# A change to a kernel

A Trainium2 kernel in raw Bass. Each change is traced through the code before it is run; then its result is given, and at the end why.

## The inputs

From the reference program:

~~~python
kernel_name = 'mk_conv_attn_hybrid_d2_conv_nchw128_r4_6133c3'
~~~

The reference program's inputs, by name, type and shape:

~~~text
x: float32 [16, 32, 56, 56]
L0_conv_w2: float32 [32, 32, 1, 3]
L0_conv_p6w: float32 [1, 32, 7, 1]
L0_conv_w7: float32 [32, 1, 1, 5]
L0_conv_w8: float32 [32, 1, 5, 5]
L0_conv_p9w: float32 [1, 1, 7, 32]
L1_attn_Wq: float32 [32, 32]
L1_attn_bq: float32 [32]
L1_attn_Wk: float32 [32, 32]
L1_attn_bk: float32 [32]
L1_attn_Wv: float32 [32, 32]
L1_attn_bv: float32 [32]
L1_ffn_router_w: float32 [32, 8]
L1_ffn_router_b: float32 [8]
L1_ffn_expert_w: float32 [8, 32, 32]
L1_ffn_expert_b: float32 [8, 32]
~~~

## The kernel

This version passes the check below. Parts that the changes do not touch are left out, as marked.

~~~python
import math
from contextlib import ExitStack
from typing import NamedTuple
import numpy as np
import concourse.bass as bass
from concourse import mybir
F32 = mybir.dt.float32
F16 = mybir.dt.float16
ALU = mybir.AluOpType
ACT = mybir.ActivationFunctionType
AX = mybir.AxisListType
N, C, H, W = 16, 32, 56, 56
P = 128
G = P // C
NG = N // G
T = H * W
TILE = 448
NT = T // TILE
TR = TILE // W
# ... lines 20 to 25 stand in the diff
XLEN = (H + 2 * XTOP) * XW + 12
XS_LEN = XLEN - 2 * (G - 1)
YW, YTOP, YLEFT = W + 4, 3, 2
# ... lines 29 to 35 stand in the diff
    ident16: object
    rev: object
    wv: object
    wv0: object
# ... lines 40 to 46 left out
    w_step: object
    w_ready: object
    sums_in: object
    res_in: object
# ... lines 51 to 57 stand in the diff
def newton_rsqrt(link, eng, r, v, t):
    link(eng.tensor_tensor(t, r, r, ALU.mult))
    link(eng.tensor_tensor(t, t, v, ALU.mult))
    link(eng.tensor_scalar(t, t, -0.5, 1.5, ALU.mult, ALU.add))
    return link(eng.tensor_tensor(r, r, t, ALU.mult))
def build_program(nc, x, wts, out):
    def scratch(name, shape, dt):
        return nc.dram_tensor(name, shape, dt, kind="Internal").ap()
# ... lines 66 to 73 stand in the diff
    }
    prepare(nc, x, wts, scr)
# ... lines 76 to 82 left out
    def sb(name, shape, dt=F32):
        return ctx.enter_context(nc.sbuf_tensor("fi_" + name, shape, dt))
# ... lines 85 to 90 left out
def prepare(nc, x, wts, scr):
    with ExitStack() as ctx:
        def sb(name, shape, dt=F32):
            return ctx.enter_context(nc.sbuf_tensor("sb_" + name, shape, dt))
# ... lines 95 to 99 left out
        ident16 = sb("ident16", [P, P], F16)
# ... lines 101 to 110 left out
        wqk0 = sb("wqk0", [C, 2, C])
# ... lines 112 to 118 stand in the diff
        TT = sb("TT", [P, 2, 4 * G, P])
        stacks = sb("stacks", [P, G * XS_LEN])
        XS = stacks[:].rearrange("p (n l) -> p n l", n=G)
# ... lines 122 to 142 stand in the diff
        gsb, gT = sb("gsb", [P, G * P]), sb("gT", [P, G * P])
# ... lines 144 to 147 left out
        psT = ps("psT", [P, 2, 512])
        psG = ps("psG", [P, 512])
        psQ = ps("psQ", [P, 3, 512])
# ... lines 151 to 154 left out
        (w_in, w_zero, w_dve, w_pe, x_in, xi_used, t2_zero, xp_ready, stat_var, stat_std, conv3_full, conv5_full,
         q_full, t2_ready, t_full, t_free, gram_done, lhs10_ready, x1_ready, tok_out, tk_in, tm_cen, tm_sq,
         tm_var, tm_std, taps_done, gram_out, gram_sum, xh_ready, y_high, res_ready, res_out, val_ready, val_out, y16_ready, k_full, ks_ready, ks_out,
         u_hi, u_ready, us_out, order) = map(sem, names.split())
# ... lines 159 to 161 left out
        tok_g = scr["tokens"].rearrange("(g n) p f -> g p n f", n=G)
# ... lines 163 to 172 stand in the diff
        def steps(step):
# ... lines 174 to 184 left out
        def _(sp):
            def load(g):
                sp.dma_start(XI, x_g[bass.ds(g, 1)].rearrange("a p t -> (a p) t")).then_inc(x_in, 16)
# ... lines 188 to 206 left out
            def fill_stacks2(g, h):
                a, z = (0, YS_CUT) if h == 0 else (YS_CUT, YS_LEN)
                sp.wait_ge(t2_ready, g * NT + (3 if h == 0 else NT))
# ... lines 210 to 221 stand in the diff
                    for n in range(G):
                        store_stacks(m, n, own[n])
                    return
# ... lines 225 to 233 stand in the diff
                    fill_stacks(0, 1)
# ... lines 235 to 254 stand in the diff
        @block.tensor
        def _(pe):
            def conv3(g, i):
                if i in (0, 3):
                    pe.wait_ge(xs_in[i // 3], (g + 1) * STRIPS)
                if i >= 2:
                    pe.wait_ge(t2_ready, g * NT + i - 1)
                for j in range(2):
                    for n in range(G):
                        last = nc.tensor.matmul(psA[C * n:C * n + C, i % 2, 0:TILE], lhs2[:, j, :],
                                                xrows(XS[:, n], XTOP + TR * i, XLEFT - 1 + j),
                                                start=(j == 0), stop=(j == 1))
                last.then_inc(conv3_full, 1)
            def turn_stack(g, n, h):
                for k in HALVES[h]:
                    u = turned_set(n, h, k)
                    if u >= 2:
                        pe.wait_ge(t_free, g * TSETS + u - 1)
                    for q in range(G):
                        a = (XTOP + 2 * (G * k + q)) * XW
                        last = nc.tensor.transpose(psT[0:GR, u % 2, q * P:(q + 1) * P], XS[:, n, a:a + GR], ident[:])
                    last.then_inc(t_full, 1)
            def correlate(g, n, h):
                place = (h * G + n) % 2
                pe.wait_ge(t_free, g * TSETS + turned_set(n, h, HALVES[h][-1]) + 1)
                for i in range(G * len(HALVES[h])):
                    q = i % G
                    last = nc.tensor.matmul(psG[C * q:C * q + C, n * P:(n + 1) * P], TT[0:GR, place, i, 0:C],
                                            TT[0:GR, place, i, :], start=(h == 0 and n == 0 and i < G),
                                            stop=(h == 1 and n == G - 1 and i >= G * (len(HALVES[h]) - 1)))
                    if i == G * len(HALVES[h]) - 1:
                        last.then_inc(gram_done, 1)
            def conv5(g, i, taps=range(7), beside=()):
                if i >= 2:
                    pe.wait_ge(x1_ready, g * NT + i - 1)
                for j in taps:
                    if j == 5 and i in (0, 2):
                        pe.wait_ge(t2s_in[i // 2], (g + 1) * STRIPS)
                    for n in range(G):
                        o = psA[C * n:C * n + C, (NT + i) % 2, 0:TILE]
                        if j < 5:
                            w, v = lhs8[:, j, :], xrows(XS[:, n], TR * i + 2 * j, 2)
                        else:
                            w, v = lhs10[:, j - 5, n, :], yrows(T2S[:, n], TR * i + YTOP * (6 - j), YLEFT)
                        last = nc.tensor.matmul(o, w, v, start=(j == 0), stop=(j == 6))
                    if j == 6:
                        last.then_inc(conv5_full, 1)
                    if j - taps[0] < len(beside):
                        part, *args = beside[j - taps[0]]
                        part(*args)
            def mix(g):
                for i in range(2):
                    pe.wait_ge(gram_out, g * 2 + i + 1)
                    nc.tensor.matmul(psT[:, i], adder[:], (gsb, gT)[i][:], start=True, stop=True).then_inc(gram_sum, 1)
            def turn_output(g):
                pe.wait_ge(x1_ready, g * NT + NT)
                for k in range(NT):
                    u = G * NT + k
                    pe.wait_ge(t_free, g * TSETS + u - 1)
                    for q in range(min(G, NC - G * k)):
# ... lines 315 to 345 stand in the diff
                if not new:
# ... lines 347 to 383 stand in the diff
            pe.wait_ge(w_dve, 1)
# ... lines 385 to 388 left out
        def _(act):
            def to_t2(g, i):
                act.wait_ge(conv3_full, g * NT + i + 1)
                nc.scalar.activation(yrows(T2[:], YTOP + TR * i, YLEFT),
                                     psA[:, i % 2, 0:TILE].rearrange("p (r w) -> p r w", w=W),
                                     ACT.Copy).then_inc(t2_ready, 1)
            def turned(g, n, h, part=slice(None)):
                place = (h * G + n) % 2
                if h * G + n >= 2:
                    act.wait_ge(gram_done, g * 2 * G + h * G + n - 1)
                for k in HALVES[h][part]:
                    u = turned_set(n, h, k)
                    a = G * (k - HALVES[h][0])
# ... lines 402 to 431 stand in the diff
                if old and not new:
                    for n in range(G + 1):
                        if n < G:
                            squares(m, n, own[n])
                            deviations(m, n)
                        if n >= 1:
                            keys(m, n - 1, own[n - 1])
# ... lines 439 to 504 stand in the diff
            act.wait_ge(stat_var, 1)
            nc.scalar.activation(rs[:], var[:], ACT.Sqrt).then_inc(stat_std, 1)
# ... lines 507 to 533 stand in the diff
                done[0] += 1
                return ins.then_inc(order, 1)
            def settled():
                dve.wait_ge(order, base[0] + done[0])
            def link(ins):
                mark(ins)
                settled()
# ... lines 541 to 560 left out
                    last = nc.vector.tensor_copy(wqkT4[:, i, s, :], wqkT[:, i, :])
# ... lines 562 to 572 stand in the diff
            def statistics(g):
                dve.wait_ge(x_in, g * 16 + 16)
                for i in range(NT):
                    last = nc.vector.bn_stats(stats[:, i, :], XI[:, i * TILE:(i + 1) * TILE])
# ... lines 577 to 579 left out
                nc.vector.tensor_scalar(var[:], mv[:, 1:2], GN_EPS, None, ALU.add).then_inc(stat_var, 1)
            def normalise(g):
# ... lines 582 to 584 left out
                nc.vector.tensor_scalar(xrows(Xp[:], XTOP, XLEFT, H), xi3, mv[:, 0:1], rs[:],
                                        ALU.subtract, ALU.mult).then_inc(xp_ready, 1)
            def taps5(rows):
                for i in rows:
                    link(nc.vector.scalar_tensor_tensor(out=x3, in0=xrows(Xp[:], 2 * i, 10, H), scalar=w8e[:, i:i + 1],
# ... lines 590 to 606 stand in the diff
                nc.vector.tensor_scalar(lvar[:], lvar[:], 1.0 / C, LN_EPS, ALU.mult, ALU.add).then_inc(tm_var, 1)
                dve.wait_ge(tm_std, r + 1)
# ... lines 609 to 630 stand in the diff
                    if i < 4:
                        link(last)
                    else:
                        last.then_inc(taps_done, 1)
# ... lines 635 to 648 left out
            def step(g, new, old, more):
# ... lines 650 to 653 left out
                def add(tiles):
                    for i in tiles:
# ... lines 656 to 662 stand in the diff
                            scale(m, n, own[n])
                            low_parts(m, n, own[n])
# ... lines 665 to 667 left out
                if new:
                    dve.wait_ge(xp_ready, g + 1)
                    if old:
                        dve.wait_ge(t_full, g * TSETS)
                    nc.vector.scalar_tensor_tensor(out=x3, in0=xrows(Xp[:], 0, 10, H), scalar=w8e[:, 0:1], in1=xi3,
                                                   op0=ALU.mult, op1=ALU.add).then_inc(xi_used, 1)
                    dve.wait_ge(xi_used, g + 1)
                    inside, end = YTOP * YW + YLEFT, (YTOP + H - 1) * YW + YLEFT + W
                    nc.vector.memset(T2[:, 0:inside], 0.0)
                    nc.vector.memset(T2[:, inside + W:inside + W + (H - 1) * YW].rearrange(
# ... lines 678 to 731 stand in the diff
                    assert done[0] == (ORDER if old else ORDER_0), done[0]
# ... lines 733 to 737 left out
def attend(nc, wts, scr, fin):
    with ExitStack() as ctx:
        def sb(name, shape, dt=F32):
            return ctx.enter_context(nc.sbuf_tensor("at_" + name, shape, dt))
# ... lines 742 to 745 left out
        B = 3
        HALF = P // 2
# ... lines 748 to 757 left out
        LEAD = 32
# ... lines 759 to 765 stand in the diff
        O = sb("O", [P, B, T])
        PR = sb("PR", [P, PRS, 2, TILE])
        PL = sb("PL", [P, PARTS, TILE])
# ... lines 769 to 772 left out
        mrow = sb("mrow", [PC, 2, 2, P], F16)
        ident = sb("ident", [P, P])
        psS = ps("psS", [P, 2, 2, 512])
# ... lines 776 to 783 stand in the diff
        LC = NF - (PARTS - 1) * PC
# ... lines 785 to 825 left out
        def _(sp):
# ... lines 827 to 834 stand in the diff
                    sp.dma_start(dst, src).then_inc(k_in[b], 16)
            def max_rows(n, p):
                sp.wait_ge(mrow_ready, n * PARTS + p + 1)
                at = (n * PARTS + p) % 2
                for h in range(2):
                    row = US[C * (2 * h + 1):C * (2 * h + 1) + 1, n % B]
                    if p < PARTS - 1:
                        a = PC * P * p
                        sp.dma_start(row[:, a:a + PC * P].rearrange("a (k c) -> a k c", k=PC),
                                     mrow[:, at, h]).then_inc(m_in, 16)
                    else:
                        a = PC * P * p
                        sp.dma_start(row[:, a:TF].rearrange("a (k c) -> a k c", k=LC),
                                     mrow[1:LC + 1, at, h]).then_inc(m_in, 16)
                        sp.dma_start(row[:, TF:T], mrow[0:1, at, h, 0:HALF]).then_inc(m_in, 16)
            def store(n):
                sp.wait_ge(o_ready, n * NT + NT)
# ... lines 852 to 887 left out
        def _(pe):
            def half_scores(n, p):
                b, at = n % B, half_slot(n, p)
                if at >= 2:
                    pe.wait_ge(p_ready, at - 1)
# ... lines 893 to 895 left out
                last.then_inc(s_full, 1)
            def scores(n, s, i):
                b, at, (t, c) = n % B, slot(n, s, i), divmod(2 * s + i, NF // 2)
                if i == 0 and s % PSTEPS == 0:
                    pe.wait_ge(m_in, rows_in(n, s // PSTEPS))
                if at >= 2:
                    pe.wait_ge(p_ready, at - 1)
                for k in range(2):
                    last = nc.tensor.matmul(psS[:, at % 2, k, 0:TILE], KS[:, b, (2 * c + k) * P:(2 * c + k + 1) * P],
                                            US[:, b, t * TILE:(t + 1) * TILE], start=True, stop=True)
                last.then_inc(s_full, 1)
            def maxima(m, i):
# ... lines 908 to 913 stand in the diff
                    c, t = unit(2 * i + j)
                    u = (US, UH)[j][HALF * j:HALF * j + HALF, b]
                    k = KS[HALF * j:HALF * j + HALF, b]
# ... lines 917 to 924 left out
                    last.then_inc(x_full, 1)
                for part in turns_at(m, i):
                    turn_max(*part)
            def turn_max(m, p):
                at = turn_place(m, p)
                pe.wait_ge(x_done, at - 2)
# ... lines 931 to 1001 left out
        def _(pool):
# ... lines 1003 to 1006 left out
            def finish_weights():
# ... lines 1008 to 1010 left out
                nc.gpsimd.tensor_tensor(fin.wz[:], fin.wz[:], fin.wz0[:], ALU.subtract).then_inc(fin.w_step, 1)
# ... lines 1012 to 1017 left out
                nc.gpsimd.tensor_tensor(fin.wz16[P // 2:P], fin.wz[P // 2:P], fin.wz16[P // 2:P],
                                        ALU.subtract).then_inc(fin.w_ready, 1)
            def rows(m, p):
                k = m * PARTS + p
                h, a = chunks_of(p), k % 2
                pool.wait_ge(x_done, turn_place(m, p) + 1)
                if p == PARTS - 1:
                    pool.wait_ge(halves_done, m + 1)
                if k >= 2:
                    pool.wait_ge(m_in, rows_in(*divmod(k - 2, PARTS)))
# ... lines 1028 to 1037 stand in the diff
        def _(dve):
            def maxima(m, i):
                at = place(m, i)
                for p in range(PARTS):
                    if m >= 1 and i == p * PC * NT // 2:
                        dve.wait_ge(negm_ready, turned_parts(m - 1, p))
                for j in range(2):
                    c, t = unit(2 * i + j)
                    dve.wait_ge(x_full, at + j + 1)
                    o = XE[:, t:t + 1] if c == NF else XM[:, t, c:c + 1]
                    nc.vector.tensor_reduce(o, psX[:, (at + j) % 3, 0:TILE], AX.X, ALU.max).then_inc(x_done, 1)
# ... lines 1049 to 1052 left out
            def max_parts(m, p):
                dve.wait_ge(x_done, place(m, last_pair(p)) + 2)
# ... lines 1055 to 1077 left out
def finish(nc, scr, out, fin):
    with ExitStack() as ctx:
        def sb(name, shape, dt=F32):
            return ctx.enter_context(nc.sbuf_tensor("fi_" + name, shape, dt))
# ... lines 1082 to 1087 left out
        KSETS = 4
        QSETS = -(-NC // G)
        EC = E * C
        ident, ident16, rev, wv, wz16, SUMS, RES = fin.ident, fin.ident16, fin.rev, fin.wv, fin.wz16, fin.SUMS, fin.RES
# ... lines 1092 to 1097 left out
        XH, SQ = sb("XH", [P, NC, C]), sb("SQ", [P, NC, C])
# ... lines 1099 to 1160 left out
        def _(pe):
# ... lines 1162 to 1209 left out
            def step(n, c, r):
# ... lines 1211 to 1213 left out
                new = not isinstance(n, int) or n < N
                more = not isinstance(n, int) or n + 1 < N
# ... lines 1216 to 1304 left out
        def _(dve):
# ... lines 1306 to 1312 left out
            def link(ins):
                mark(ins)
                settled()
# ... lines 1316 to 1340 left out
            def step(n, c, r):
                b = c % 2
                new = not isinstance(n, int) or n < N
# ... lines 1344 to 1451 left out
~~~

## The check

Each version is built for the chip and then run in the instruction-level simulator with its race detector on. The run must end, and the outputs must be finite and agree with the reference within bounds. A version can fail by a data race, a semaphore race, a deadlock, NaN or inf, wrong values, a read of memory that it has not written, or a refusal by the build. The simulator fills memory that was never written with NaN and refuses most reads of bytes that still belong to an earlier tile.

## Change 1, to the kernel above

~~~diff
--- before.py
+++ after.py
@@ -20,6 +20,8 @@
 NC = -(-T // P)
 LAST = T - (NC - 1) * P
 NP = NC // 2
+JC = NP + 1
+TQ = JC * P
 E = 8
 GN_EPS, LN_EPS = 1e-5, 1e-5
 XW, XTOP, XLEFT = W + 6, 4, 6
@@ -29,7 +31,7 @@
 YLEN = (H + 2 * YTOP) * YW + 8
 YS_LEN = (H + YTOP) * YW + 4
 GR = 2 * XW
-ORDER_0, ORDER = 15, 55
+ORDER_0, ORDER = 15, 51
 ORDER_F = 29
 class Ahead(NamedTuple):
     ident: object
@@ -51,7 +53,9 @@
 class Places(NamedTuple):
     TK: object
     XH: object
+    XR: object
     Y16: object
+    Y: object
     US: object
     SQ: object
     KS: object
@@ -66,8 +70,8 @@
     scr = {
         "res": scratch("residual", (N, P, NC * C), F32),
         "val": scratch("values", (N, P, NC * C), F32),
-        "ks": scratch("key_stacks", (N, P, T), F16),
-        "us": scratch("query_stacks", (N, P, T), F16),
+        "ks": scratch("key_stacks", (N, P, TQ), F16),
+        "us": scratch("query_stacks", (N, P, TQ), F16),
         "sums": scratch("sums", (N, P, T), F32),
         "tokens": scratch("tokens", (N, P, NC * C), F32),
         "ident": wts["ident"],
@@ -112,7 +116,7 @@
         wqkT = sb("wqkT", [C, 2, C])
         wqkT4 = sb("wqkT4", [C, 2, G, C])
         mfull = sb("mfull", [P, P])
-        mstack = sb("mstack", [P, P], F16)
+        mhi, mlo = sb("mhi", [P, P], F16), sb("mlo", [P, P], F16)
         X1 = sb("X1", [P, NC * P])
         Xp = sb("Xp", [P, XLEN])
         T2 = sb("T2", [P, YLEN])
@@ -122,21 +126,24 @@
         stacks2 = sb("stacks2", [P, G * YS_LEN])
         T2S = stacks2[:].rearrange("p (n l) -> p n l", n=G)
         XI = T2[:, 0:T]
-        TM = stacks2[:, 0:G * NC * C]
-        def token_places(tk, xh, yu, ks):
-            return Places(tk, xh, yu.rearrange("p (k s c) -> p k s c", k=NC, s=G), yu[:, 0:T],
+        YS_CUT = 23 * YW
+        TM = stacks2[:, YS_CUT:YS_CUT + 2 * NC * C].rearrange("p (n k c) -> p n k c", n=2, k=NC)
+        def token_places(tk, xh, y16, us, ks):
+            xr = xh.rearrange("p (r j c) -> p r j c", r=2, c=C)
+            y = y16.rearrange("p (j r s c) -> p r j s c", r=2, s=2, c=C)
+            return Places(tk, xh[:, 0:NC * C].rearrange("p (k c) -> p k c", c=C), xr, y16, y, us,
                           ks[:, 0:2 * NC * C].bitcast(F32).rearrange("p (k c) -> p k c", c=C), ks)
-        TK, XH = sb("TK", [P, NC, C]), sb("XH", [P, NC, C])
-        YU, KS = sb("YU", [P, NC * P], F16), sb("KS", [P, T], F16)
-        first = token_places(TK[:], XH[:], YU[:], KS[:])
-        own = [first]
-        size = NC * C + NC * P // 2 + T // 2
+        TK, XH = sb("TK", [P, 2, NC, C]), sb("XH", [P, 2 * JC * C])
+        Y16, US, KS = sb("Y16", [P, TQ], F16), sb("US", [P, TQ], F16), sb("KS", [P, TQ], F16)
+        first = [token_places(TK[:, n % 2], XH[:], Y16[:], US[:], KS[:]) for n in range(G)]
+        own = [first[0]]
+        XH_LEN = 2 * JC * C
+        size = XH_LEN + 3 * TQ // 2
         for n in range(1, G):
             v = stacks[:, (n - 1) * size:n * size]
-            own.append(token_places(TM[:, n * NC * C:(n + 1) * NC * C].rearrange("p (k c) -> p k c", c=C),
-                                    v[:, 0:NC * C].rearrange("p (k c) -> p k c", c=C),
-                                    v[:, NC * C:NC * C + NC * P // 2].bitcast(F16),
-                                    v[:, NC * C + NC * P // 2:size].bitcast(F16)))
+            f16 = [v[:, XH_LEN + i * TQ // 2:XH_LEN + (i + 1) * TQ // 2].bitcast(F16) for i in range(3)]
+            own.append(token_places(TK[:, n] if n < 2 else TM[:, n - 2],
+                                    v[:, 0:XH_LEN], *f16))
         stats = sb("stats", [P, NT, 6])
         mv = sb("mv", [P, 2])
         var, rs, tmp1 = sb("var", [P, 1]), sb("rs", [P, 1]), sb("tmp1", [P, 1])
@@ -163,10 +170,10 @@
         def image(name, r):
             return scr[name][bass.ds(r, 1)].rearrange("a p f -> (a p) f")
         NW = 14
-        KSETS = 4
+        KSETS, QSETS, QTILE = 2, 4, TQ // 4
         TSETS = G * NT + NT
         HALVES = (range(0, 3), range(3, NT))
-        XS_CUT, YS_CUT = 32 * XW, 23 * YW
+        XS_CUT = 32 * XW
         STRIPS = 16 * G * G
         HG = G // 2
         STRIP_ORDER = [p for k in range(G) for j in range(HG) for p in ((j, (HG + j + k) % G), (HG + j, (j + k) % G))]
@@ -210,12 +217,17 @@
                 for n, s in STRIP_ORDER:
                     sp.dma_start(T2S[C * s:C * s + C, n, a:z],
                                  T2[C * n:C * n + C, YW * s + a:YW * s + z]).then_inc(t2s_in[h], 16)
-            def store_stacks(m, n, z=first):
+            def store_keys(m, n, z):
                 r = m * G + n
-                sp.wait_ge(ks_ready, m * G * KSETS + (n + 1) * KSETS)
+                sp.wait_ge(ks_ready, (r + 1) * KSETS)
                 sp.dma_start(image("ks", r), z.KS).then_inc(ks_out, 16)
-                sp.wait_ge(u_ready, m * G * NT + (n + 1) * NT)
+            def store_queries(m, n, z):
+                r = m * G + n
+                sp.wait_ge(u_ready, (r + 1) * QSETS)
                 sp.dma_start(image("us", r), z.US).then_inc(us_out, 16)
+            def store_stacks(m, n, z):
+                store_keys(m, n, z)
+                store_queries(m, n, z)
             def step(g, new, old, more):
                 m = g - 1
                 if old and not new:
@@ -225,9 +237,9 @@
                 if old:
                     sp.wait_ge(conv5_full, g * NT)
                     fill_stacks(g, 1)
+                    fill_stacks2(g, 0)
+                    store_stacks(m, 0, first[0])
                     sp.wait_ge(tok_out, m * 16 + 16)
-                    fill_stacks2(g, 0)
-                    store_stacks(m, 0)
                 else:
                     sp.wait_ge(xp_ready, 1)
                     fill_stacks(0, 0)
@@ -235,20 +247,21 @@
                     fill_stacks2(0, 0)
                 fill_stacks2(g, 1)
                 if old:
-                    store_stacks(m, 1)
+                    store_stacks(m, 1, first[1])
+                    store_keys(m, 2, first[2])
                 if more:
                     sp.wait_ge(taps_done, g + 1)
                     for h in range(2):
                         sp.wait_ge(t2s_in[h], (g + 1) * STRIPS)
                     load(g + 1)
                 if old:
-                    store_stacks(m, 2)
+                    store_queries(m, 2, first[2])
                 if more:
                     sp.wait_ge(xp_ready, g + 2)
                     sp.wait_ge(conv5_full, g * NT + 4)
                     fill_stacks(g + 1, 0)
                 if old:
-                    store_stacks(m, 3)
+                    store_stacks(m, 3, first[3])
             steps(step)
             for done in (res_out, val_out, ks_out, us_out):
                 sp.wait_ge(done, N * 16)
@@ -315,31 +328,32 @@
                         a = (G * k + q) * P
                         last = nc.tensor.transpose(psT[:, u % 2, q * P:(q + 1) * P], X1[:, a:a + P], ident[:])
                     last.then_inc(t_full, 1)
-            def turn_keys(m, n, s, z=first):
+            def turn_keys(m, n, s, z):
+                r = m * G + n
                 if s == 0:
-                    pe.wait_ge(y16_ready, m * G + n + 1)
-                if s == 0 and z is not first:
-                    pe.wait_ge(u_ready, (m * G + n) * NT)
-                if s == 3:
-                    pe.wait_ge(ks_ready, (m * G + n) * KSETS + 1)
+                    pe.wait_ge(y16_ready, r + 1)
+                    if r >= 1:
+                        pe.wait_ge(u_ready, r * QSETS)
                 o = psQ[:, s % 3].bitcast(F16)
-                for q in range(min(8, NC - 8 * s)):
-                    last = nc.tensor.transpose(o[:, q * P:(q + 1) * P], z.Y16[:, 8 * s + q].rearrange("p s c -> p (s c)"),
-                                               ident16[:])
+                for q in range(min(8, JC - 8 * s)):
+                    j = 8 * s + q
+                    last = nc.tensor.transpose(o[:, q * P:(q + 1) * P], z.Y16[:, j * P:(j + 1) * P], ident16[:])
                 last.then_inc(k_full, 1)
-            def queries(m, n, i, z=first):
+            def queries(m, n, i, z):
+                r = m * G + n
                 if i == 0:
-                    pe.wait_ge(ks_ready, (m * G + n) * KSETS + KSETS)
-                elif i >= 3:
-                    pe.wait_ge(u_ready, (m * G + n) * NT + i - 2)
-                nc.tensor.matmul(psQ[:, (KSETS + i) % 3, 0:TILE], mstack[:], z.KS[:, i * TILE:(i + 1) * TILE],
-                                 start=True, stop=True).then_inc(q_full, 1)
+                    pe.wait_ge(ks_ready, (r + 1) * KSETS)
+                elif i == 3:
+                    pe.wait_ge(u_ready, r * QSETS + 1)
+                o, k = psQ[:, (KSETS + i) % 3, 0:QTILE], z.KS[:, i * QTILE:(i + 1) * QTILE]
+                nc.tensor.matmul(o, mhi[:], k, start=True, stop=False)
+                nc.tensor.matmul(o, mlo[:], k, start=False, stop=True).then_inc(q_full, 1)
             def step(g, new, old, more):
                 m = g - 1
                 def keys_of(n):
-                    return [(turn_keys, m, n, s) for s in range(KSETS)] if old else []
+                    return [(turn_keys, m, n, s, first[n]) for s in range(KSETS)] if old else []
                 def queries_of(n):
-                    return [(queries, m, n, i) for i in range(NT)] if old else []
+                    return [(queries, m, n, i, first[n]) for i in range(QSETS)] if old else []
                 def run(parts):
                     for part, *args in parts:
                         part(*args)
@@ -347,37 +361,43 @@
                     for n in range(G):
                         for s in range(KSETS):
                             turn_keys(m, n, s, own[n])
-                        for i in range(NT):
+                        for i in range(QSETS):
                             queries(m, n, i, own[n])
                     return
-                asked = []
-                def ask(count):
-                    part = asked[:count]
-                    del asked[:count]
-                    return part
-                for h in range(2):
-                    for i in ((0, 1, 2), (3, 4, 5, 6))[h]:
-                        conv3(g, i)
-                        run(ask(2))
-                    turn_stack(g, 0, h)
-                    turn_stack(g, 1, h)
-                    correlate(g, 0, h)
-                    turn_stack(g, 2, h)
-                    correlate(g, 1, h)
-                    turn_stack(g, 3, h)
-                    correlate(g, 2, h)
-                    run(keys_of(h))
-                    correlate(g, 3, h)
-                    asked[:] = queries_of(h)
+                for i in range(3):
+                    conv3(g, i)
+                turn_stack(g, 0, 0)
+                turn_stack(g, 1, 0)
+                correlate(g, 0, 0)
+                turn_stack(g, 2, 0)
+                correlate(g, 1, 0)
+                run(keys_of(0))
+                turn_stack(g, 3, 0)
+                correlate(g, 2, 0)
+                correlate(g, 3, 0)
+                for i in range(3, NT):
+                    conv3(g, i)
+                    run(queries_of(0)[i - 3:i - 2])
+                turn_stack(g, 0, 1)
+                turn_stack(g, 1, 1)
+                correlate(g, 0, 1)
+                run(keys_of(1))
+                turn_stack(g, 2, 1)
+                correlate(g, 1, 1)
+                run(queries_of(1)[0:2])
+                turn_stack(g, 3, 1)
+                correlate(g, 2, 1)
+                run(queries_of(1)[2:4])
+                correlate(g, 3, 1)
                 pe.wait_ge(t2_ready, g * NT + NT)
-                conv5(g, 0, range(0, 2), ask(2))
+                conv5(g, 0, range(0, 2))
                 mix(g)
-                conv5(g, 0, range(2, 5), ask(3))
-                conv5(g, 1, range(0, 5), ask(2))
+                conv5(g, 0, range(2, 5))
+                conv5(g, 1, range(0, 5))
                 pe.wait_ge(lhs10_ready, g + 1)
                 for i in range(2):
-                    conv5(g, i, range(5, 7))
-                between = {2: keys_of(2), 3: queries_of(2), 5: keys_of(3), 6: queries_of(3)}
+                    conv5(g, i, range(5, 7), keys_of(2)[i:i + 1])
+                between = {2: queries_of(2), 4: keys_of(3), 5: queries_of(3)}
                 for i in range(2, NT):
                     conv5(g, i, beside=between.get(i, ()))
                 turn_output(g)
@@ -402,30 +422,32 @@
                     act.wait_ge(t_full, g * TSETS + u + 1)
                     nc.scalar.activation(TT[0:GR, place, a:a + G, :], psT[0:GR, u % 2].rearrange("p (q s) -> p q s", q=G),
                                          ACT.Copy).then_inc(t_free, 1)
-            def squares(m, n, z=first):
-                if n >= 1 and z is first:
+            def squares(m, n, z):
+                if n >= 1 and z is first[n]:
                     act.wait_ge(ks_out, m * G * 16 + n * 16)
                 act.wait_ge(tm_cen, m * G + n + 1)
                 nc.scalar.activation(z.SQ, z.XH, ACT.Square).then_inc(tm_sq, 1)
             def deviations(m, n):
                 act.wait_ge(tm_var, m * G + n + 1)
                 nc.scalar.activation(lrs[:], lvar[:], ACT.Sqrt).then_inc(tm_std, 1)
-            def high_parts(m, n, z=first):
-                if n >= 1 and z is first:
-                    act.wait_ge(us_out, m * G * 16 + n * 16)
-                act.wait_ge(xh_ready, m * G + n + 1)
-                for s in (0, 2):
-                    nc.scalar.activation(z.Y16[:, :, s, :], z.XH, ACT.Copy).then_inc(y_high, 1)
-            def keys(m, n, z=first):
+            def high_parts(m, n, z):
+                r = m * G + n
+                if r >= 1:
+                    act.wait_ge(k_full, r * KSETS)
+                act.wait_ge(xh_ready, r + 1)
+                nc.scalar.activation(z.Y[:, :, :, 0, :], z.XR, ACT.Copy).then_inc(y_high, 1)
+            def keys(m, n, z):
                 for s in range(KSETS):
                     a = 8 * s * P
-                    w = min(8 * P, T - a)
+                    w = min(8 * P, TQ - a)
                     act.wait_ge(k_full, (m * G + n) * KSETS + s + 1)
                     nc.scalar.activation(z.KS[:, a:a + w], psQ[:, s % 3].bitcast(F16)[:, 0:w], ACT.Copy).then_inc(ks_ready, 1)
-            def query_high(m, n, tiles=range(NT), z=first):
+            def query_high(m, n, tiles, z):
+                if n >= 1 and z is first[n]:
+                    act.wait_ge(us_out, m * G * 16 + n * 16)
                 for i in tiles:
-                    act.wait_ge(q_full, (m * G + n) * NT + i + 1)
-                    nc.scalar.activation(z.US[:, i * TILE:(i + 1) * TILE], psQ[:, (KSETS + i) % 3, 0:TILE],
+                    act.wait_ge(q_full, (m * G + n) * QSETS + i + 1)
+                    nc.scalar.activation(z.US[:, i * QTILE:(i + 1) * QTILE], psQ[:, (KSETS + i) % 3, 0:QTILE],
                                          ACT.Copy).then_inc(u_hi, 1)
             def step(g, new, old, more):
                 m = g - 1
@@ -439,66 +461,70 @@
                         if n < G:
                             high_parts(m, n, own[n])
                         if n >= 1:
-                            query_high(m, n - 1, z=own[n - 1])
+                            query_high(m, n - 1, range(QSETS), own[n - 1])
                     return
                 if old:
                     act.wait_ge(t_free, g * TSETS)
-                    act.dma_start(tok_g[bass.ds(m, 1), :, 1:G].rearrange("a p n f -> (a p) n f"),
-                                  TM.rearrange("p (n f) -> p n f", n=G)[:, 1:G]).then_inc(tok_out, 16)
+                    act.dma_start(tok_g[bass.ds(m, 1), :, 2:G].rearrange("a p n f -> (a p) n f"),
+                                  TM.rearrange("p n k c -> p n (k c)")).then_inc(tok_out, 16)
                 act.wait_ge(t2_zero, g + 1)
-                for h in range(2):
-                    if h == 1 and old:
-                        keys(m, 0)
-                    for i in ((0, 1, 2), (3, 4, 5, 6))[h]:
-                        to_t2(g, i)
-                        if h == 1 and old:
-                            query_high(m, 0, range(NT)[2 * (i - 3):2 * (i - 2)])
-                    if h == 0 and old:
-                        squares(m, 0)
-                    turned(g, 0, h)
-                    if h == 0 and old:
-                        deviations(m, 0)
-                    if h == 1 and old:
-                        squares(m, 1)
-                    turned(g, 1, h, slice(0, 2))
-                    if h == 1 and old:
-                        deviations(m, 1)
-                    turned(g, 1, h, slice(2, None))
-                    if h == 0 and old:
-                        high_parts(m, 0)
-                    turned(g, 2, h)
-                    if h == 1 and old:
-                        high_parts(m, 1)
-                    turned(g, 3, h)
-                if old:
-                    keys(m, 1)
-                    query_high(m, 1)
-                if old:
-                    squares(m, 2)
-                    deviations(m, 2)
-                    high_parts(m, 2)
-                    keys(m, 2)
-                    query_high(m, 2)
+                for i in range(3):
+                    to_t2(g, i)
+                if old:
+                    squares(m, 0, first[0])
+                turned(g, 0, 0)
+                if old:
+                    deviations(m, 0)
+                turned(g, 1, 0)
+                if old:
+                    high_parts(m, 0, first[0])
+                turned(g, 2, 0)
+                if old:
+                    keys(m, 0, first[0])
+                turned(g, 3, 0)
+                for i in range(3, NT):
+                    to_t2(g, i)
+                    if old:
+                        query_high(m, 0, (i - 3,), first[0])
+                turned(g, 0, 1, slice(0, 2))
+                if old:
+                    squares(m, 1, first[1])
+                turned(g, 0, 1, slice(2, None))
+                turned(g, 1, 1, slice(0, 2))
+                if old:
+                    deviations(m, 1)
+                turned(g, 1, 1, slice(2, None))
+                if old:
+                    high_parts(m, 1, first[1])
+                    keys(m, 1, first[1])
+                turned(g, 2, 1)
+                if old:
+                    query_high(m, 1, (0, 1), first[1])
+                turned(g, 3, 1)
+                if old:
+                    query_high(m, 1, (2, 3), first[1])
+                    for n in (2, 3):
+                        squares(m, n, first[n])
+                        deviations(m, n)
+                        high_parts(m, n, first[n])
+                        if n == 2:
+                            keys(m, n, first[n])
+                            query_high(m, n, range(QSETS), first[n])
                 if more:
                     act.wait_ge(stat_var, g + 2)
                     nc.scalar.activation(rs[:], var[:], ACT.Sqrt).then_inc(stat_std, 1)
                 if old:
-                    squares(m, 3)
-                    deviations(m, 3)
-                    high_parts(m, 3)
-                    keys(m, 3)
-                    query_high(m, 3)
+                    keys(m, 3, first[3])
+                    query_high(m, 3, range(QSETS), first[3])
                     act.wait_ge(res_out, m * G * 16 + G * 16)
-                if new:
-                    act.wait_ge(conv5_full, g * NT + NT)
-                    tm4 = TM.rearrange("p (n k c) -> p n k c", n=G, k=NC)
-                    for k in range(NT):
-                        u = G * NT + k
-                        q = min(G, NC - G * k)
-                        act.wait_ge(t_full, g * TSETS + u + 1)
-                        v = psT[:, u % 2, 0:q * P].rearrange("p (q n c) -> p n q c", n=G, c=C)
-                        nc.scalar.activation(TK[:, G * k:G * k + q, :], v[:, 0], ACT.Copy)
-                        nc.scalar.activation(tm4[:, 1:G, G * k:G * k + q, :], v[:, 1:G], ACT.Copy).then_inc(t_free, 1)
+                act.wait_ge(conv5_full, g * NT + NT)
+                for k in range(NT):
+                    u = G * NT + k
+                    q = min(G, NC - G * k)
+                    act.wait_ge(t_full, g * TSETS + u + 1)
+                    v = psT[:, u % 2, 0:q * P].rearrange("p (q n c) -> p n q c", n=G, c=C)
+                    nc.scalar.activation(TK[:, :, G * k:G * k + q, :], v[:, 0:2], ACT.Copy)
+                    nc.scalar.activation(TM[:, :, G * k:G * k + q, :], v[:, 2:G], ACT.Copy).then_inc(t_free, 1)
                 if old:
                     act.wait_ge(ks_out, m * G * 16 + G * 16)
                     act.wait_ge(us_out, m * G * 16 + G * 16)
@@ -507,27 +533,28 @@
             steps(step)
         @block.gpsimd
         def _(pool):
-            def store_tokens(m, n, z=first, alone=False):
+            def store_tokens(m, n, z, more):
                 r = m * G + n
                 pool.wait_ge(res_ready, r + 1)
                 pool.dma_start(image("res", r), z.TK.rearrange("p k c -> p (k c)")).then_inc(res_out, 16)
                 pool.wait_ge(val_ready, r + 1)
                 pool.dma_start(image("val", r), z.XH.rearrange("p k c -> p (k c)")).then_inc(val_out, 16)
-                if n + 1 < G and not alone:
+                if n < 2 and more:
                     if n == 0:
                         pool.wait_ge(tok_out, m * 16 + 16)
                     pool.wait_ge(res_out, m * G * 16 + (n + 1) * 16)
-                    pool.dma_start(TK[:].rearrange("p k c -> p (k c)"), image("tokens", r + 1)).then_inc(tk_in, 16)
+                    pool.dma_start(TK[:, n].rearrange("p k c -> p (k c)"), image("tokens", r + 2)).then_inc(tk_in, 16)
             def step(g, new, old, more):
                 if old:
                     for n in range(G):
                         pool.wait_ge(xh_ready, (g - 1) * G + n + 1)
-                        z = first if new else own[n]
+                        z = first[n] if new else own[n]
                         nc.gpsimd.tensor_tensor(z.TK, z.TK, z.XH, ALU.add).then_inc(res_ready, 1)
-                        store_tokens(g - 1, n, z, not new)
+                        store_tokens(g - 1, n, z, new)
             steps(step)
         @block.vector
         def _(dve):
+            added = [0]
             done = [0]
             base = [0]
             def mark(ins):
@@ -562,11 +589,15 @@
             last.then_inc(w_dve, 1)
             dve.wait_ge(w_pe, 1)
             link(nc.vector.tensor_scalar(mfull[:], psG[:, 0:P], 1.0 / math.sqrt(C), None, ALU.mult))
-            link(nc.vector.tensor_copy(mstack[:], mfull[:]))
-            link(nc.vector.tensor_tensor(mstack[P // 2:P], mfull[P // 2:P], mstack[P // 2:P], ALU.subtract))
-            for s in (1, 3):
-                link(nc.vector.memset(mstack[C * s:C * s + 1, :], 0.0))
-                link(nc.vector.memset(mstack[:, C * s:C * s + 1], 0.0))
+            link(nc.vector.tensor_copy(mhi[:], mfull[:]))
+            link(nc.vector.tensor_tensor(mlo[:], mfull[:], mhi[:], ALU.subtract))
+            for w in (mhi, mlo):
+                for h in range(2):
+                    for q in range(2):
+                        a = (2 * q + 1 - h) * C
+                        link(nc.vector.memset(w[P // 2 * h:P // 2 * h + P // 2, a:a + C], 0.0))
+                    link(nc.vector.memset(w[P // 2 * h + C:P // 2 * h + C + 1, :], 0.0))
+            link(nc.vector.memset(XH[:, NC * C:], 0.0))
             nc.vector.memset(tmp1[:], 0.0).then_inc(w_dve, 1)
             x3 = X1[:, 0:T].rearrange("p (r w) -> p r w", w=W)
             xi3 = XI.rearrange("p (r w) -> p r w", w=W)
@@ -590,17 +621,17 @@
                                                         in1=x3, op0=ALU.mult, op1=ALU.add))
             def per_token(a):
                 return a[:].unsqueeze(2).broadcast_to([P, NC, C])
-            def centre(m, n, z=first):
-                if n == 0 or z is not first:
+            def centre(m, n, z):
+                if n < 2 or z is not first[n]:
                     dve.wait_ge(t_free, m * TSETS + TSETS)
                 else:
-                    dve.wait_ge(tk_in, m * (G - 1) * 16 + n * 16)
+                    dve.wait_ge(tk_in, m * 2 * 16 + (n - 1) * 16)
                 link(nc.vector.tensor_reduce(lsum[:], z.TK, AX.X, ALU.add))
                 link(nc.vector.tensor_scalar(lsum[:], lsum[:], 1.0 / C, None, ALU.mult))
-                if n >= 1 and z is first:
+                if n >= 1 and z is first[n]:
                     dve.wait_ge(val_out, m * G * 16 + n * 16)
                 nc.vector.tensor_tensor(z.XH, z.TK, per_token(lsum), ALU.subtract).then_inc(tm_cen, 1)
-            def scale(m, n, z=first):
+            def scale(m, n, z):
                 r = m * G + n
                 dve.wait_ge(tm_sq, r + 1)
                 link(nc.vector.tensor_reduce(lvar[:], z.SQ, AX.X, ALU.add))
@@ -609,22 +640,21 @@
                 link(nc.vector.reciprocal(lrs[:], lrs[:]))
                 newton_rsqrt(link, nc.vector, lrs[:], lvar[:], ltmp[:])
                 nc.vector.tensor_tensor(z.XH, z.XH, per_token(lrs), ALU.mult).then_inc(xh_ready, 1)
-            def low_parts(m, n, z=first):
+            def low_parts(m, n, z):
                 r = m * G + n
                 dve.wait_ge(xh_ready, r + 1)
-                dve.wait_ge(y_high, r * 2 + 1)
-                link(nc.vector.tensor_tensor(z.Y16[:, :, 1, :], z.XH, z.Y16[:, :, 0, :], ALU.subtract))
-                link(nc.vector.tensor_copy(z.Y16[:, :, 3, :], z.Y16[:, :, 1, :]))
-                dve.wait_ge(y_high, r * 2 + 2)
-                nc.vector.memset(z.Y16[:, :, :, 0:1], 1.0).then_inc(y16_ready, 1)
+                dve.wait_ge(y_high, r + 1)
+                link(nc.vector.tensor_tensor(z.Y[:, :, :, 1, :], z.XR, z.Y[:, :, :, 0, :], ALU.subtract))
+                nc.vector.memset(z.Y16.rearrange("p (a c) -> p a c", c=C)[:, :, 0:1], 1.0).then_inc(y16_ready, 1)
                 dve.wait_ge(res_ready, r + 1)
                 nc.vector.memset(z.XH[:, :, 0:1], 1.0).then_inc(val_ready, 1)
-            def query_low(m, n, z=first, tiles=range(NT)):
+            def query_low(m, n, z, tiles=range(QSETS)):
                 for i in tiles:
-                    dve.wait_ge(u_hi, (m * G + n) * NT + i + 1)
-                    v = z.US[P // 2:P, i * TILE:(i + 1) * TILE]
-                    nc.vector.tensor_tensor(v, psQ[P // 2:P, (KSETS + i) % 3, 0:TILE], v, ALU.subtract).then_inc(u_ready, 1)
+                    dve.wait_ge(u_hi, (m * G + n) * QSETS + i + 1)
+                    v = z.US[P // 2:P, i * QTILE:(i + 1) * QTILE]
+                    nc.vector.tensor_tensor(v, psQ[P // 2:P, (KSETS + i) % 3, 0:QTILE], v, ALU.subtract).then_inc(u_ready, 1)
             def taps_row(rows):
+                dve.wait_ge(x1_ready, added[0])
                 for i in rows:
                     last = nc.vector.scalar_tensor_tensor(out=x3, in0=yrows(T2[:], YTOP, i, H), scalar=w7e[:, i:i + 1],
                                                           in1=x3, op0=ALU.mult, op1=ALU.add)
@@ -656,7 +686,10 @@
                         dve.wait_ge(conv5_full, g * NT + i + 1)
                         v = X1[:, i * TILE:(i + 1) * TILE]
                         nc.vector.tensor_tensor(v, psA[:, (NT + i) % 2, 0:TILE], v, ALU.add).then_inc(x1_ready, 1)
+                        added[0] += 1
                 if old and not new:
+                    for n in range(1, G):
+                        link(nc.vector.memset(own[n].XR[:, 1, NP], 0.0))
                     for n in range(G + 1):
                         if n < G:
                             centre(m, n, own[n])
@@ -678,54 +711,59 @@
                         "p (r w) -> p r w", w=YW)[:, :, 0:YW - W], 0.0)
                     nc.vector.memset(T2[:, end:YLEN], 0.0).then_inc(t2_zero, 1)
                 if old:
-                    centre(m, 0)
+                    z = first[0]
+                    centre(m, 0, z)
                     taps5((1,))
-                    scale(m, 0)
+                    scale(m, 0, z)
                     taps5((2,))
-                    low_parts(m, 0)
-                    taps5((3,))
-                    query_low(m, 0)
-                    centre(m, 1)
-                    taps5((4,))
-                    scale(m, 1)
-                    low_parts(m, 1)
+                    low_parts(m, 0, z)
+                    taps5((3, 4))
+                    query_low(m, 0, z)
+                    z = first[1]
+                    centre(m, 1, z)
                 else:
                     taps5((1, 2, 3, 4))
                 dve.wait_ge(t2_ready, g * NT + NT)
-                taps_row((0, 1))
+                taps_row((0,))
+                if old:
+                    scale(m, 1, z)
+                    taps_row((1,))
+                    low_parts(m, 1, z)
+                    taps_row((2,))
+                    query_low(m, 1, z)
                 mixing(g)
                 if old:
-                    query_low(m, 1, tiles=range(0, 3))
+                    z = first[2]
+                    centre(m, 2, z)
                 new_weights(g)
                 if old:
-                    query_low(m, 1, tiles=range(3, NT))
-                taps_row((2, 3, 4))
+                    scale(m, 2, z)
+                else:
+                    taps_row((1, 2))
+                add((0,))
+                if old:
+                    low_parts(m, 2, z)
+                add((1,))
+                taps_row((3, 4))
                 dve.wait_ge(taps_done, g + 1)
-                add((0,))
-                if old:
-                    centre(m, 2)
-                add((1,))
-                if old:
-                    scale(m, 2)
-                    low_parts(m, 2)
+                if old:
+                    query_low(m, 2, z)
                 add((2,))
+                if old:
+                    z = first[3]
+                    centre(m, 3, z)
+                    scale(m, 3, z)
+                add((3,))
+                if old:
+                    low_parts(m, 3, z)
                 if more:
                     statistics(g + 1)
-                if old:
-                    query_low(m, 2)
-                add((3,))
+                add((4,))
                 if more:
                     normalise(g + 1)
                 if old:
-                    centre(m, 3)
-                add((4,))
-                if old:
-                    scale(m, 3)
-                    low_parts(m, 3)
-                add((5,))
-                if old:
-                    query_low(m, 3)
-                add((6,))
+                    query_low(m, 3, z)
+                add((5, 6))
                 if old:
                     dve.wait_ge(val_out, m * G * 16 + G * 16)
                 if more:
@@ -759,7 +797,7 @@
         LAG = 2
         DELAY = 2
         PRS = 8
-        LOADS = 6
+        LOADS = 19
         ROWS = 2 * PARTS + 2
         KS, US, UH = sb("KS", [P, B, T], F16), sb("US", [P, B, T], F16), sb("UH", [P, B, T], F16)
         V = sb("V", [P, B, NC + 1, C])
@@ -776,8 +814,8 @@
         psX = ps("psX", [P, 3, 512])
         psV = ps("psV", [P, 512])
         k_in = [sem(f"k_in{b}") for b in range(B)]
-        names = ("c_in zeroed s_full p_ready p_used v_full x_full x_done negm_ready halves_done mrow_ready m_in o_ready order")
-        (c_in, zeroed, s_full, p_ready, p_used, v_full, x_full, x_done, negm_ready, halves_done, mrow_ready, m_in,
+        names = ("c_in zeroed row_zeroed s_full p_ready p_used v_full x_full x_done negm_ready halves_done mrow_ready m_in o_ready order")
+        (c_in, zeroed, row_zeroed, s_full, p_ready, p_used, v_full, x_full, x_done, negm_ready, halves_done, mrow_ready, m_in,
          o_ready, order) = map(sem, names.split())
         o_out = [sem(f"o_out{b}") for b in range(B)]
         block = ctx.enter_context(nc.Block())
@@ -827,8 +865,16 @@
             def load(n):
                 b = n % B
                 val = scr["val"][n]
-                for dst, src in ((KS[:, b], scr["ks"][n]), (US[:, b], scr["us"][n]),
-                                 (UH[HALF:P, b], scr["us"][n, 0:HALF]),
+                ks, us = scr["ks"][n], scr["us"][n]
+                parts = []
+                for r, (a, z) in enumerate(((0, TQ), (TQ, T))):
+                    k = ks[HALF * r:HALF * r + HALF, 0:z - a]
+                    hi, lo = (us[HALF * h + C * r:HALF * h + C * r + C, 0:z - a] for h in range(2))
+                    parts += [(KS[0:HALF, b, a:z], k), (KS[HALF:P, b, a:z], k), (US[0:C, b, a:z], hi),
+                              (US[C + 1:HALF, b, a:z], hi[1:C]), (US[HALF:HALF + C, b, a:z], lo),
+                              (US[HALF + C + 1:P, b, a:z], lo[1:C]), (UH[HALF:HALF + C, b, a:z], hi),
+                              (UH[HALF + C + 1:P, b, a:z], hi[1:C])]
+                for dst, src in (*parts,
                                  (V[:, b, 0:NF].rearrange("p k c -> p (k c)"), val[:, 0:NF * C]),
                                  (V[0:HALF, b, NF], val[0:HALF, NF * C:NC * C]),
                                  (V[HALF:P, b, NC], val[0:HALF, NF * C:NC * C])):
@@ -908,6 +954,7 @@
                 b, at = m % B, place(m, i)
                 if i == 0:
                     pe.wait_ge(k_in[b], 16 * LOADS * (m // B + 1))
+                    pe.wait_ge(row_zeroed, m + 1)
                 if at + 1 >= 3:
                     pe.wait_ge(x_done, at - 1)
                 for j in range(2):
@@ -1028,10 +1075,18 @@
                 nc.gpsimd.tensor_copy(mrow[0:h, a, 0], mt[0:h, a]).then_inc(order, 1)
                 pool.wait_ge(order, k + 1)
                 nc.gpsimd.tensor_tensor(mrow[0:h, a, 1], mt[0:h, a], mrow[0:h, a, 0], ALU.subtract).then_inc(mrow_ready, 1)
+            def zero_row(n):
+                nc.gpsimd.memset(US[C:C + 1, n % B], 0.0).then_inc(row_zeroed, 1)
+            for b in range(B):
+                nc.gpsimd.memset(UH[HALF + C:HALF + C + 1, b], 0.0)
+                zero_row(b)
             finish_weights_zero()
             for m in range(N):
                 for p in range(PARTS):
                     rows(m, p)
+                    if p == 1 and m >= 1 and m - 1 + B < N:
+                        pool.wait_ge(v_full, m * NT)
+                        zero_row(m - 1 + B)
                 if m == B + 1:
                     finish_weights()
         @block.vector
~~~

### Trace

1. Hunks in order.
   - Constants: JC = 13, TQ = 1664, ORDER 55 to 51. Places gains XR and Y. DRAM stacks shrink to TQ columns.
   - SBUF: mstack becomes mhi/mlo. TM shrinks to two images at YS_CUT. TK holds two images. Y16, US and KS are split, and the `own` places are resized.
   - SP: keys and queries are stored separately, and `tok_out` is waited for later.
   - PE: KSETS = 2, QSETS = 4, QTILE = 416; two matmuls per query tile into psQ, and a new interleave.
   - ACT: new order; `k_full` guards Y16 and `us_out` guards US.
   - Pool: tokens r+2 go into TK[:, n], counted on `tk_in`.
   - DVE: block masks, XH pad memset, `added`, a wait in `taps_row`, and taps moved among the adds.
   - attend: LOADS = 19, split loads, `row_zeroed`, `zero_row`.

2. Shapes. NC = 25 and NP = 12, so JC = 13. XH has 832 columns, and the pad 800:832 is chunk r=1, j=12. `memset(XH[:, NC * C:], 0.0)` writes it, and `memset(own[n].XR[:, 1, NP], 0.0)` does so in the drain. `z.XH` covers only 0:800, so the pad survives. KS as SQ needs 1600 of 1664 halfwords. The own places take 3 * 3328 = 9984 words of 4 * 3974 = 15896. All fit.

3. TM. YS_CUT = 1380, so TM is 1380:2980 of stacks2, inside T2S[:, 0] (length 3544). `fill_stacks2(g, 0)` writes only 0:1380 of each stack. Does it hit TM before the token store? It does not, and `fill_stacks2(g, 1)` comes after `sp.wait_ge(tok_out, m * 16 + 16)`. Closed.

4. psQ. Keys use slots 0 and 1; queries 0..3 use 2, 0, 1, 2. Query 1 overwrites key set 0, guarded by `pe.wait_ge(ks_ready, (r + 1) * KSETS)`. Query 3 reuses slot 2, guarded by `r * QSETS + 1`. The next image's keys wait for `r * QSETS`. A key tile is 8 * 128 fp16 = 2048 bytes, one bank; 416 fp32 is 1664 bytes. The group is start=True then start=False in one bank, with nothing between. Closed.

5. Masks. Input half h zeroes columns (2q+1-h)*32: h=0 zeroes 32 and 96, h=1 zeroes 0 and 64. Output block r therefore comes from input half r. Row 32 of each half, the duplicate ones row, is zeroed. Loads take `hi` from rows 32r and `lo` from 64+32r, which matches. The memsets start at partitions 0, 32, 64 and 96. Values hold.

6. Y16, US and XH reuse. For r = 4, `high_parts` waits `k_full >= 8`, so the transposes of image 3 are done. US is rewritten only after `us_out`. For n = 0 the previous step ends on the `ks_out` and `us_out` totals. XH is rewritten after `val_out`. Closed.

7. Order count. Per image: centre 2, scale 1+1+4 = 6, low_parts now 1, so 9. 4 * 9 + 15 = 51. The taps still give 4 + 4 links, so the assertion agrees.

8. attend loads. Two column ranges times 8 copies is 16, plus 3 for V: 19. Row 32 of US and row 96 of UH are skipped and zeroed by Pool. PE waits `row_zeroed >= m + 1`. Row 96 of US is read only by `scores` and `half_scores`, both after `m_in`. For m=1, zero_row(3) rewrites slot 0 after `v_full >= 7`, when image 0 is finished. Does this stop rows(m, 2) for ever? Rows 0 and 1 are already passed, and the two mt slots are free for parts 2 and 3. The placement of maxima is partly left out; no cycle shows in the printed lines.

9. tk_in. At m=0, Pool issues tokens 2 into TK[:, 0] after `res_out >= 16`, then tokens 3 into TK[:, 1] after `res_out >= 32`. `centre(m, 2)` waits `tk_in >= 16`. Must the first have landed before the second is issued? In the old order, `xh_ready` of an image followed the centre that waited for its tokens. Now image 1 comes straight from TK, and no wait on `tk_in` stands between the two loads. The Trainium skill's DMA page says that two DMAs sharing a semaphore can fill each other's count, and that one queue does not order completion. This is a possible semaphore race. Whether the detector counts it for one queue is not shown.

10. X1 on DVE. The old order ran taps_row (2, 3, 4) before any add. The new order is add((0,)), add((1,)), taps_row((3, 4)). Tap 3 reads and writes all of x3, X1[:, 0:T], including the tile 1 that `add((1,))` has just written. The adds carry `x1_ready`, not `link`. The only closing line is `dve.wait_ge(x1_ready, added[0])`. The vector page says that the per-op drain does not make a same-engine read-after-write safe, so this wait is necessary.

11. Is `added[0]` right on each trip? It is a Python integer, raised when an add is built. With a fully unrolled step, g=0 gives 0 then 2, g=1 gives 7 then 9, g=2 gives 14 then 16: all correct. With a device loop whose body is built once, g=0 gives 2, and the body carries 7 and 9 for every trip. At g=1 that is exact. At g=2 tap 3 needs 2*7 + 2 = 16 but waits for 9, already met. At a peeled g=3, the count built is 16 against a needed 23, also already met.

12. Which form does `steps` have? Its body is left out. The printed signs: `bass.ds(g, 1)`, the flags new/old/more passed in separately, and `base[0] + done[0]` with a fixed ORDER per step, asserted. A fixed count per step is needed only where g is not a Python number. Against it stand `if r >= 1` in `turn_keys` and `high_parts`, which test r as if it were an integer. The signs lean to a loop, without settling it.

13. Does another wait cover tap 3 at g=2? `dve.wait_ge(taps_done, g + 1)` stands after taps_row((3, 4)). Between add((1,)) and tap 3 there is only the stale wait. The link inside low_parts precedes add((1,)). Nothing orders X1 tile 1's write before tap 3's read.

14. Drain step. The memsets of `own[n].XR` touch stacks after add 6 has waited for the last `conv5_full`, so PE has finished reading. They are linked. Closed.

15. Weighing. Buffers, banks, masks and counts close. Two items stay open: the `tk_in` count shared by two loads, and the build-time `added[0]`, stale from the second trip if the step is a device loop. The second gives an unordered X1 write and read in both later steps on every schedule, so it ranks first. The forecast is a data race on X1, with a pass quite possible if the steps are unrolled.

Verdict before the run: it fails with a data race (chance of passing: 38 in 100).

### Result

The version deadlocked.

~~~text
DeadlockException: Deadlock detected!
simulate(): machine quiescent with 8 timeline(s) still parked — deadlock:
  Core 0: PE waits for DVE, DVE waits for PE.
  The program has branches, so an instruction said to be still to come may never run.
  Core 0: PE is stuck at I-1415 (EventSemaphore, just before kernel.py:340): y16_ready (Sem134) is 2 and must be >= 3. DVE I-4263 (Memset, kernel.py:648) would add 1, but comes 3 instructions after I-4258, where DVE is stuck; 13 more instructions would add to it.
  Core 0: DVE is stuck at I-4258 (TensorTensor, kernel.py:688): conv5_full (Sem111) is 7 and must be >= 8. PE I-1427 (Matmult, kernel.py:312) would add 1, but comes 12 instructions after I-1415, where PE is stuck; 20 more instructions would add to it.
  Core 0: ACT is stuck at I-3318 (Activation, kernel.py:444): k_full (Sem135) is 4 and must be >= 5. PE I-1423 (Matmult, kernel.py:340) would add 1, but comes 8 instructions after I-1415, where PE is stuck; 27 more instructions would add to it.
  Core 0: SP is stuck at I-218 (DMACopy, kernel.py:223): ks_ready (Sem136) is 4 and must be >= 6. ACT I-3318 (Activation, kernel.py:444) would add 1, but ACT is stuck at it; 27 more instructions would add to it.
  Core 0: PL is stuck at I-3858 (DMACopy, kernel.py:541): val_ready (Sem132) is 2 and must be >= 3. DVE I-4265 (Memset, kernel.py:650) would add 1, but comes 4 instructions after I-4258, where DVE is stuck; 13 more instructions would add to it.
~~~

## Trying a fix

PE waits in `turn_keys` of image 2 for `y16_ready` 3; DVE waits in `add((0,))` for `conv5_full` 8. In step g=1 the change places key set 0 of image 2 beside tap 5 of tile 0, before tap 6, which raises `conv5_full` to 8. DVE builds `low_parts(m, 2, z)`, which gives `y16_ready` 3, only after `add((0,))`. Each waits for the other; ACT, SP and Pool only follow. A repair must raise `y16_ready` without tile 0's last tap. `low_parts` needs only `scale`, ACT's high part and Pool's sum, so it moves before `add((0,))`, and PE's interleave stays. Images 1 and 3 have no such cycle. The remaining counts (28 for `k_full`, 21 for `conv5_full`) fit unrolled steps, so `added` is exact. Step 9's shared `tk_in` gets a Pool wait.

~~~diff
--- before.py
+++ after.py
@@ -543,4 +543,6 @@
                     if n == 0:
                         pool.wait_ge(tok_out, m * 16 + 16)
+                    else:
+                        pool.wait_ge(tk_in, m * 2 * 16 + 16)
                     pool.wait_ge(res_out, m * G * 16 + (n + 1) * 16)
                     pool.dma_start(TK[:, n].rearrange("p k c -> p (k c)"), image("tokens", r + 2)).then_inc(tk_in, 16)
@@ -739,10 +741,8 @@
                 if old:
                     scale(m, 2, z)
+                    low_parts(m, 2, z)
                 else:
                     taps_row((1, 2))
-                add((0,))
-                if old:
-                    low_parts(m, 2, z)
-                add((1,))
+                add((0, 1))
                 taps_row((3, 4))
                 dve.wait_ge(taps_done, g + 1)
~~~

`low_parts` now precedes `add((0,))`, so `y16_ready` reaches 3 while PE stands between taps 5 and 6 of tile 0; then tap 6 runs and DVE goes on. Its inputs from ACT and Pool do not depend on tile 0. The Pool wait needs only a load already issued and orders the second load's increments after the first's. The linked count stays 51. The remaining risk is in what the deadlock hid: later steps, the drain, and `attend` with its Pool wait on `v_full` among left-out lines. Chance of passing: 77 in 100.

The patched version failed with a data race.

~~~text
RaceCondition: Serialization hazard (Pool instruction with Q7 core 0 writing SBUF partitions 32-47 then Pool instruction with Q7 core 2 writing SBUF partitions 32-47): the earlier instruction is Pool instruction #65 and engine Pool is only synchronized with Pool instructions through #59 when the current instruction issues; two Q7 cores both reading, or both writing, the same 16 SBUF partitions at the same time can corrupt data and hang the Pool engine (seen on trn2 hardware). Make the Pool engine wait for the earlier instruction's completion before it issues the current one.
Earlier instruction:
I-22665 :  PL Memset out=[dt.float16@at_US_set+307328:[[9408, 1], [1, 3136]]] mode=Const constant=0  update:S[at_row_zeroed]++1
Current instruction:
I-22666 :  PL Memset out=[dt.float32@fi_wv_set:[[33, 128], [1, 33]]] mode=Const constant=0 
~~~

### A second try, on top of the first

The deadlock is gone; another fault that it hid now shows, in `attend`. Pool instruction #65 is the last of the six memsets in `for b in range(B)`: `zero_row(2)` writes row `US[C:C + 1]`. Its operand starts at partition 32, so Q7 core 0 serves partitions 32-47. The next memset, of `fi_wv` over 128 partitions, starts at partition 0, so core 2 serves them. Pool is synchronized only through #59, so both cores may write there together. The change put the row memsets directly before `finish_weights_zero()`. A repair must wait for #65 there: `row_zeroed` at `B`. The `UH` memsets start at partition 96, are also core 0's and precede it. In the loop, Pool's own `order` waits in `rows` separate each later `zero_row` from `finish_weights()`.

~~~diff
--- before.py
+++ after.py
@@ -1081,4 +1081,5 @@
                 nc.gpsimd.memset(UH[HALF + C:HALF + C + 1, b], 0.0)
                 zero_row(b)
+            pool.wait_ge(row_zeroed, B)
             finish_weights_zero()
             for m in range(N):
~~~

Three `zero_row` calls raise `row_zeroed` to 3 before the wait, and they depend on nothing else, so the wait cannot hang. It closes the gap between #65 and the first full-width memset. Later increments come after the wait, and PE's thresholds stay as they were. The remaining risk is `attend` beyond this point: the 19 loads, the `v_full` wait inside the row loop and the left-out lines of `finish`. Chance of passing: 77 in 100.

The patched version passed the check.

The check passed, so the moved `low_parts` and the `row_zeroed` wait cure the two reported faults in the simulator; nothing was run on a chip. Tile 0's add now stands behind image 2's low parts. The first try's "A repair must raise `y16_ready` without tile 0's last tap" is too strict: placing the keys of image 2 after tap 6 would break the same cycle from PE's side. No run tested the `tk_in` wait alone. The last cause's "separate each later `zero_row` from `finish_weights()`" needs `PARTS` above 2, which is not printed, so it is a guess there.

## Why change 1 failed

Each queue waited for an increment that stood behind the other queue's wait; the code and the message both show it. The Trainium skill's page on debugging hangs names an unsatisfiable set of semaphore waits as a cause, so a chip would hang too. Before the change the third image's keys stood beside tile 2, and its `low_parts` came before `add((2,))`.

The second fault has its own rule, from the skill's GPSIMD page and the race message: consecutive Pool instructions do not order the Q7 cores against each other. The core is counted from the operand's start partition, so a one-row memset and a full-width memset can bring two cores to the same sixteen partitions. A completion wait or an explicit drain must separate them. Before the change no one-row memsets stood directly in front of `finish_weights_zero()`.

The trace in hindsight. Step 4 checked `turn_keys` for slot reuse only. No step set the new place of `keys_of(2)` against the DVE order, so step 15 was wrong to leave only two items open. Step 10 even listed the adds, but asked only about X1. Writing PE as "tap 5, keys, tap 6" beside DVE as "`add((0,))`, `low_parts`" shows the cycle.

Step 15 ranked a conditional race first, "on every schedule", though step 12 had not settled whether the step is a device loop. Step 12 leaned the wrong way. The message's counts of instructions still to come fit four unrolled steps with one set of key tiles per image. The unrolled case of step 11 is then the true one, and step 13 was wrong to call the wait stale. The patched version keeps `added[0]` and its wait.

Step 9 asked a sound question. Increments of two loads in flight together are not ordered across DMA engines, so the second of two such loads could fill the count of the first. The patched version makes Pool wait for the first load, but no run reported a race there or tested that wait alone.

Step 8 followed `row_zeroed` from Pool to PE and asked about a hang. It did not ask which Q7 core serves a one-row memset, nor what Pool runs next. Step 5 listed start partitions for the DVE memsets; the same list for Pool, beside the full-width memset that follows, would have shown the second fault.

To carry over. When work is slipped between the matmuls of a group whose last matmul carries the signal, list what that work waits for and check that its producer does not first wait for that same signal. When a Pool instruction starts at another partition than an earlier one whose completion Pool has not waited for, check that a wait keeps two Q7 cores off the same partitions.
